# A change to a kernel

A Trainium2 kernel in raw Bass for eight cores. Each change is traced through the code before it is run; then its result is given, and at the end why.

## The inputs

From the reference program:

~~~python
kernel_name = 'mk_sandwich_d1_jaxref_1024_971cbe'
def setup_inputs(seed: int = 0):
    np.random.seed(seed)
    _w = jnp.asarray
    def _L0_attn_setup():
        import jax, jax.numpy as jnp
        import numpy as np
        B, N, D_IN, D_OUT = (4, 2048, 1024, 1024)
        key = jax.random.key(seed)
        k = jax.random.split(key, 6)
        x = jax.random.normal(k[0], (B, N, D_IN), dtype=jnp.float32)
        sc_in = 1.0 / np.sqrt(D_IN)
        sc_out = 1.0 / np.sqrt(D_OUT)
        W_spin = jax.random.uniform(k[1], (D_OUT, D_IN), jnp.float32, -sc_in, sc_in)
        b_spin = jax.random.uniform(k[2], (D_OUT,), jnp.float32, -sc_in, sc_in)
        W_global = jax.random.uniform(k[3], (D_OUT, D_OUT), jnp.float32, -sc_out, sc_out)
        W_J = jax.random.uniform(k[4], (D_OUT, D_OUT), jnp.float32, -sc_out, sc_out)
        beta = jnp.ones((1,), dtype=jnp.float32)
        return {'x': x, 'W_spin': W_spin, 'b_spin': b_spin, 'W_global': W_global, 'W_J': W_J, 'beta': beta}
    _L0_attn_in = _L0_attn_setup()
    def _L0_ffn_setup():
        import jax, jax.numpy as jnp
        import numpy as np
        DIM = 1024
        HIDDEN = 3072
        SCALE = 1.0 / 127.0
        def _dequant(w_int, dtype):
            return w_int.astype(dtype) * jnp.asarray(SCALE, dtype)
        key = jax.random.key(seed)
        k_x, k_g, k_u, k_d = jax.random.split(key, 4)
        x = jax.random.normal(k_x, (4, 2048, DIM), dtype=jnp.float32)
        w_gate = jax.random.randint(k_g, (HIDDEN, DIM), -127, 128, dtype=jnp.int32)
        w_up = jax.random.randint(k_u, (HIDDEN, DIM), -127, 128, dtype=jnp.int32)
        w_down = jax.random.randint(k_d, (DIM, HIDDEN), -127, 128, dtype=jnp.int32)
        return {'x': x, 'w_gate': w_gate, 'w_up': w_up, 'w_down': w_down}
    _L0_ffn_in = _L0_ffn_setup()
    _d = {
        "L0_attn_x": _L0_attn_in["x"],
        "L0_attn_W_spin": _L0_attn_in["W_spin"],
        "L0_attn_b_spin": _L0_attn_in["b_spin"],
        "L0_attn_W_global": _L0_attn_in["W_global"],
        "L0_attn_W_J": _L0_attn_in["W_J"],
        "L0_attn_beta": _L0_attn_in["beta"],
        "L0_ffn_w_gate": _L0_ffn_in["w_gate"],
        "L0_ffn_w_up": _L0_ffn_in["w_up"],
        "L0_ffn_w_down": _L0_ffn_in["w_down"],
    }
    _x0 = _d["L0_attn_x"]
    _d["L0_attn_x"] = jax.random.normal(jax.random.fold_in(jax.random.key(seed), 1), (4, 4096, 1024), dtype=_x0.dtype)
    del _x0
    return _d
~~~

## The kernel

This version passes the check below.

~~~python
import numpy as np
from contextlib import ExitStack
import concourse.bass as bass
import concourse.mybir as mybir
from concourse.bass_utils import run_bass_kernel_spmd
F32 = mybir.dt.float32
BF16 = mybir.dt.bfloat16
I32 = mybir.dt.int32
AF = mybir.ActivationFunctionType
ALU = mybir.AluOpType
AX = mybir.AxisListType
P = 128
N = 4096
T = 2048
D = 1024
H = 3072
KC = D // P
HC = H // P
NT = N // P
NQ = T // P
NBLK = N // 512
EPS = 1e-5
INV32 = 1.0 / 32.0
INV127 = 1.0 / 127.0
RSQRT_MAGIC = float(0x5F3759DF)
KB = 1024
XSLOTS = 8
XAHEAD = 6
PHASE_A = ([("s", 0, 0), ("s", 1, 0), ("s", 0, 1), ("s", 1, 1)]
           + [(kind, b, h) for kind, b in
              [("e", 0), ("e", 1), ("s", 2), ("s", 3), ("s", 4), ("e", 2),
               ("s", 5), ("s", 6), ("s", 7), ("e", 3)] for h in range(2)])
DONE = {(kind, b): 4 * pos + 4 for pos, (kind, b, h) in enumerate(PHASE_A)
        if h == 1}
N_GRP = 4 * len(PHASE_A)
NPT = 8
SCALED_BY = "dpapdaad"
UNITS = ([(0, 0), (0, 1), (0, 2), (1, 0), (1, 1), (1, 2), (0, 3), (1, 3)]
         + [(hb, tb) for hb in range(2, HC) for tb in range(4)])
N_UNIT = len(UNITS)
LAST_UNIT = {hb: max(n for n, u in enumerate(UNITS) if u[0] == hb)
             for hb in range(HC)}
def build_program():
    nc = bass.Bass("TRN2", target_bir_lowering=False)
    x_d = nc.dram_tensor("x", [N, D], F32, kind="ExternalInput").ap()
    wspT_d = nc.dram_tensor("wspT", [D, D], F32, kind="ExternalInput").ap()
    wjT_d = nc.dram_tensor("wjT", [D, D], F32, kind="ExternalInput").ap()
    wglT_d = nc.dram_tensor("wglT", [D, D], F32, kind="ExternalInput").ap()
    bcol_d = nc.dram_tensor("b_col", [P, KC], F32, kind="ExternalInput").ap()
    beta_d = nc.dram_tensor("beta_col", [P, 1], F32, kind="ExternalInput").ap()
    wg_d = nc.dram_tensor("wg", [HC, P, KC, P], I32, kind="ExternalInput").ap()
    wu_d = nc.dram_tensor("wu", [HC, P, KC, P], I32, kind="ExternalInput").ap()
    wdT_d = nc.dram_tensor("wdT", [H, D], I32, kind="ExternalInput").ap()
    out_d = nc.dram_tensor("out", [T, D], F32, kind="ExternalOutput").ap()
    x1_d = nc.dram_tensor("x1_sc", [T, D], F32, kind="ExternalOutput").ap()
    x_t = x_d.rearrange("(k p) d -> k p d", p=P)
    x1_t = x1_d.rearrange("(k p) d -> k p d", p=P)
    out_t = out_d.rearrange("(k p) d -> k p d", p=P)
    wsp_r = wspT_d.rearrange("(j p) d -> p j d", p=P)
    wj_r = wjT_d.rearrange("(j p) d -> p j d", p=P)
    wgl_r = wglT_d.rearrange("(j p) d -> p j d", p=P)
    wd_r = wdT_d.rearrange("(c p) d -> p c d", p=P)
    ctx = ExitStack()
    with ctx:
        def sem(name):
            return ctx.enter_context(nc.semaphore(name))
        def sems(name, n):
            return [sem(f"{name}{i}") for i in range(n)]
        d_x = sems("d_x", XSLOTS)
        d_wa = sems("d_wa", KC)
        d_wb = sems("d_wb", 4)
        d_wj = sems("d_wj", 4)
        d_wgl = sem("d_wgl")
        d_small = sem("d_small")
        d_xnT = sems("d_xnT", XSLOTS)
        d_stok = sems("d_stok", 4)
        d_pT = sems("d_pT", 4)
        d_xn2T = sem("d_xn2T")
        d_xr = sems("d_xr", 2)
        d_x1st = sems("d_x1st", 2)
        d_gu = sems("d_gu", 3)
        d_wd = sem("d_wd")
        d_x1ld = sems("d_x1ld", 4)
        d_out = sems("d_out", 4)
        v_seq = sem("v_seq")
        l_id = sem("l_id")
        v_var0 = sem("v_var0")
        v_rb0 = sem("v_rb0")
        v_xn = sem("v_xn")
        v_mf = sem("v_mf")
        v_g = sem("v_g")
        v_sev = sem("v_sev")
        v_nmax = sem("v_nmax")
        v_z = sem("v_z")
        v_x1 = sem("v_x1")
        v_xn2 = sem("v_xn2")
        v_h = sem("v_h")
        v_var4 = sem("v_var4")
        v_o = sem("v_o")
        a_warm = sem("a_warm")
        a_sd0 = sem("a_sd0")
        a_xn = sem("a_xn")
        l_xn = sem("l_xn")
        a_xnT = sem("a_xnT")
        a_ev = sem("a_ev")
        a_exp = sem("a_exp")
        a_tanh = sem("a_tanh")
        a_silu = sem("a_silu")
        a_sd4 = sem("a_sd4")
        a_out = sem("a_out")
        p_tr = sem("p_tr")
        p_grp = sem("p_grp")
        p_g = sem("p_g")
        p_qk = sem("p_qk")
        p_pv = sem("p_pv")
        p_gate = sem("p_gate")
        p_up = sem("p_up")
        p_dn = sem("p_dn")
        l_sg = sem("l_sg")
        base = (nc.sbuf_base + 31) // 32 * 32
        def at(name, shape, dt, off):
            return nc.alloc_sbuf_tensor_at(name, shape, dt, offset=base + off)
        eT = at("eT", [P, KC, T], BF16, 0)
        xn2T = at("xn2T", [P, KC, T], BF16, 0)
        s_FM = at("s_FM", [P, KC, N], BF16, 32 * KB)
        s_tok = at("s_tok", [P, NT, D], BF16, 96 * KB)
        xs = at("xs", [P, XSLOTS, D], F32, 96 * KB)
        xn = at("xn", [P, XSLOTS, D], BF16, 128 * KB)
        xnT = [at("xnT_0", [P, KC, 512], BF16, 144 * KB),
               at("xnT_1", [P, KC, 512], BF16, 152 * KB),
               at("xnT_2", [P, KC, 512], BF16, 192 * KB)]
        wjT = at("wjT_sb", [P, KC, D], BF16, 160 * KB)
        wspT = at("wspT_sb", [P, KC, D], BF16, 176 * KB)
        wglT = at("wglT_sb", [P, KC, D], BF16, 176 * KB)
        S_sb = at("S_sb", [P, 4, 1024], F32, 160 * KB)
        pT = at("pT", [P, NT, P], BF16, 176 * KB)
        sg = at("sg", [P, D], F32, 184 * KB)
        g_bc = at("g_bc", [P, D], F32, 188 * KB)
        xr = at("xr", [P, 2, D], F32, 192 * KB)
        a_bf = at("a_bf", [P, D], BF16, 200 * KB)
        mf_bc = at("mf_bc", [P, KC, P], BF16, 200 * KB)
        xn2 = at("xn2", [P, D], BF16, 202 * KB)
        ident = at("ident", [P, P], BF16, 202 * KB)
        wgu = at("wgu", [P, 3, 2, KC, P], BF16, 32 * KB)
        silu_b = at("silu_b", [P, 2, 512], F32, 44 * KB)
        h_act = at("h_act", [P, HC, T], BF16, 48 * KB)
        wdT = at("wdT_sb", [P, HC, D], BF16, 144 * KB)
        x1b = at("x1b", [P, 4, D], F32, 0)
        ob = at("ob", [P, 4, D], F32, 16 * KB)
        so = [204 * KB]
        def small(name, n):
            t = at(name, [P, n], F32, so[0])
            so[0] += (4 * n + 31) // 32 * 32
            return t
        b_col = small("b_col_sb", KC)
        beta_col = small("beta_sb", 1)
        eps_col = small("eps_col", 1)
        st6 = small("st6", 48)
        mv0 = small("mv0", 2 * NPT)
        mv = small("mv", 8)
        nw = small("nw", 12)
        sd0 = small("sd0", NPT)
        ri0 = small("ri0", NPT)
        nb0 = small("nb0", NPT)
        racc = small("racc", KC * NBLK)
        mf = small("mf", KC)
        mx = small("mx", 8)
        nmx = small("nmx", 2)
        rs = small("rs", 8)
        rtot = small("rtot", 2)
        rinv = small("rinv", 2)
        c1 = small("c1", NQ)
        mv4 = small("mv4", 4)
        sd4 = small("sd4", 2)
        r4 = small("r4", 2)
        nm4 = small("nm4", 2)
        c4 = small("c4", 2)
        assert base + so[0] <= nc.sbuf_usable_end
        ps = ctx.enter_context(nc.psum_tensor("ps", [P, 8, 512], F32))
        def bank(i):
            return ps[:, i, :]
        def bank2(i):
            return ps[:, i:i + 2, :].rearrange("p a f -> p (a f)")
        def tbank(i):
            return ps[:, i, :].bitcast(BF16)
        def p_view(q):
            return S_sb[:, q, :].bitcast(BF16)[:, 0:1024]
        def scaled(k):
            e = SCALED_BY[k]
            return ({"d": v_xn, "a": a_xn, "p": l_xn}[e],
                    SCALED_BY[:k + 1].count(e))
        ND0 = SCALED_BY.count("d")
        def pv_bank(t):
            return 6 if t < NQ - 1 else 2
        block = ctx.enter_context(nc.Block())
        def sync_prog(sp):
            def xn_transpose(k):
                b = k // 4
                sp.wait_ge(v_xn, ND0 + k - NPT + 1)
                if b >= 3:
                    sp.wait_ge(p_grp, DONE[("s", b - 3)])
                sp.dma_start_transpose(
                    out=xnT[b % 3][:, :, (k % 4) * P:(k % 4 + 1) * P],
                    in_=xn[:, k % XSLOTS, :]).then_inc(d_xnT[k % XSLOTS], 16)
            def x_load(k):
                old = k - XSLOTS
                if old >= NPT:
                    sp.wait_ge(v_xn, ND0 + old - NPT + 1)
                else:
                    sp.wait_ge(*scaled(old))
                sp.dma_start(out=xs[:, k % XSLOTS, :], in_=x_t[k]
                             ).then_inc(d_x[k % XSLOTS], 16)
            sp.wait_ge(d_wj[1], 16)
            for k in range(NPT, NPT + XAHEAD):
                x_load(k)
            for k in range(NPT, NT):
                xn_transpose(k)
                if k + XAHEAD < NT:
                    x_load(k + XAHEAD)
            for g in range(4):
                sp.wait_ge(a_ev, DONE[("s", 2 * g + 1)])
                if g == 0:
                    sp.wait_ge(v_xn, ND0 + NT - NPT)
                    sp.wait_ge(a_xn, SCALED_BY.count("a"))
                    sp.wait_ge(l_xn, SCALED_BY.count("p"))
                if g == 2:
                    sp.wait_ge(p_tr, NPT)
                    for i in range(XSLOTS):
                        sp.wait_ge(d_xnT[i], 16 * (NT // XSLOTS - 1))
                if g == 3:
                    sp.wait_ge(p_grp, DONE[("s", 7)])
                for j in range(KC):
                    sp.dma_start_transpose(
                        out=s_tok[:, 8 * g:8 * g + 8, j * P:(j + 1) * P],
                        in_=s_FM[:, j, g * 1024:(g + 1) * 1024]
                        ).then_inc(d_stok[g], 16)
            for t in range(NQ + 2):
                u = t - 2
                for q in range(4):
                    if t < NQ:
                        sp.wait_ge(a_exp, 4 * t + q + 1)
                        if t == 0:
                            sp.wait_ge(p_g, 1)
                        else:
                            sp.wait_ge(p_pv, 4 * (t - 1) + q + 1)
                        sp.dma_start_transpose(
                            out=pT[:, 8 * q:8 * q + 8, :], in_=p_view(q)
                            ).then_inc(d_pT[q], 16)
                    if q == 1 and u >= 0:
                        sp.wait_ge(v_xn2, u + 1)
                        sp.wait_ge(p_qk, 4 * (u + 1))
                        sp.dma_start_transpose(
                            out=xn2T[:, :, u * P:(u + 1) * P], in_=xn2[:]
                            ).then_inc(d_xn2T, 16)
            def x1_load(t):
                if t < 4:
                    sp.wait_ge(p_up, N_UNIT)
                    sp.wait_ge(d_x1st[t % 2], 16 * (NQ // 2))
                else:
                    sp.wait_ge(v_o, t - 3)
                sp.dma_start(out=x1b[:, t % 4, :], in_=x1_t[t]
                             ).then_inc(d_x1ld[t % 4], 16)
            for t in range(4):
                x1_load(t)
            for t in range(NQ):
                if t + 4 < NQ:
                    x1_load(t + 4)
                if t < NQ - 1:
                    sp.wait_ge(a_out, t + 1)
                    sp.dma_start(out=out_t[t], in_=ob[:, t % 4, :]
                                 ).then_inc(d_out[t % 4], 16)
            for nb in range(2):
                sp.wait_ge(a_out, NQ + nb)
                sp.dma_start(out=out_t[NQ - 1][:, nb * 512:(nb + 1) * 512],
                             in_=ob[:, 3, nb * 512:(nb + 1) * 512]
                             ).then_inc(d_out[3], 16)
            for i in range(4):
                sp.wait_ge(d_out[i], 16 * (NQ // 4) + (16 if i == 3 else 0))
            for i in range(2):
                sp.wait_ge(d_x1st[i], 16 * (NQ // 2))
        def pool_prog(gp):
            gp.dma_start(out=b_col[:], in_=bcol_d).then_inc(d_small, 16)
            gp.dma_start(out=beta_col[:], in_=beta_d).then_inc(d_small, 16)
            gp.memset(ident[:], 1.0).then_inc(l_id, 1)
            gp.wait_ge(l_id, 1)
            gp.affine_select(out=ident[:], in_=ident[:], pattern=[[-1, P]],
                             compare_op=ALU.is_equal, fill=0.0, base=0,
                             channel_multiplier=1).then_inc(l_id, 1)
            for k in range(NPT):
                if SCALED_BY[k] == "p":
                    gp.wait_ge(v_rb0, k + 1)
                    gp.tensor_scalar(out=xn[:, k, :], in0=xs[:, k, :],
                                     scalar1=mv0[:, 2 * k:2 * k + 1],
                                     scalar2=ri0[:, k:k + 1],
                                     op0=ALU.subtract, op1=ALU.mult
                                     ).then_inc(l_xn, 1)
            gp.wait_ge(d_x[6], 16)
            for j in range(KC):
                gp.dma_start(out=wspT[:, j, 0:512], in_=wsp_r[:, j, 0:512]
                             ).then_inc(d_wa[j], 16)
            for i in range(4):
                gp.dma_start(out=wspT[:, 2 * i:2 * i + 2, 512:1024],
                             in_=wsp_r[:, 2 * i:2 * i + 2, 512:1024]
                             ).then_inc(d_wb[i], 16)
            for i in range(4):
                gp.dma_start(out=wjT[:, 2 * i:2 * i + 2, :],
                             in_=wj_r[:, 2 * i:2 * i + 2, :]
                             ).then_inc(d_wj[i], 16)
            gp.wait_ge(p_grp, DONE[("s", 7)])
            for i in range(4):
                gp.dma_start(out=wglT[:, 2 * i:2 * i + 2, :],
                             in_=wgl_r[:, 2 * i:2 * i + 2, :]
                             ).then_inc(d_wgl, 16)
            for t in range(2):
                gp.dma_start(out=xr[:, t, :], in_=x_t[t]).then_inc(d_xr[t], 16)
            gp.wait_ge(v_g, 1)
            for t in range(1, NQ + 2):
                if t - 1 < NQ:
                    gp.wait_ge(d_stok[(t - 1) // 8], 128)
                    if t >= 2:
                        gp.wait_ge(a_tanh, t - 1)
                    gp.tensor_tensor(out=sg[:], in0=s_tok[:, t - 1, :],
                                     in1=g_bc[:], op=ALU.add
                                     ).then_inc(l_sg, 1)
                if t == NQ:
                    gp.wait_ge(p_qk, 4 * NQ)
                    gp.wait_ge(d_pT[3], 16 * NQ)
                    for hb in range(3):
                        gp.dma_start(out=wgu[:, hb, 0], in_=wg_d[hb]
                                     ).then_inc(d_gu[hb], 16)
                        gp.dma_start(out=wgu[:, hb, 1], in_=wu_d[hb]
                                     ).then_inc(d_gu[hb], 16)
                u = t - 2
                if u >= 0:
                    gp.wait_ge(v_x1, u + 1)
                    gp.dma_start(out=x1_t[u], in_=xr[:, u % 2, :]
                                 ).then_inc(d_x1st[u % 2], 16)
                    if t < NQ:
                        gp.wait_ge(d_x1st[t % 2], 16 * (t // 2))
                        gp.wait_ge(v_xn2, u + 1)
                        gp.dma_start(out=xr[:, t % 2, :], in_=x_t[t]
                                     ).then_inc(d_xr[t % 2], 16)
            gp.wait_ge(a_tanh, NQ)
            for hb in range(3, HC):
                gp.wait_ge(p_up, LAST_UNIT[hb - 3] + 1)
                gp.dma_start(out=wgu[:, hb % 3, 0], in_=wg_d[hb]
                             ).then_inc(d_gu[hb % 3], 16)
                gp.dma_start(out=wgu[:, hb % 3, 1], in_=wu_d[hb]
                             ).then_inc(d_gu[hb % 3], 16)
                if 6 <= hb < 18 and hb % 2 == 0:
                    i = (hb - 6) // 2
                    gp.dma_start(out=wdT[:, 4 * i:4 * i + 4, :],
                                 in_=wd_r[:, 4 * i:4 * i + 4, :]
                                 ).then_inc(d_wd, 16)
        def pe_prog(pe):
            def tile_transposes(k):
                pe.wait_ge(*scaled(k))
                for j in range(KC):
                    tr = pe.transpose(tbank(k)[:, j * P:(j + 1) * P],
                                      xn[:, k, j * P:(j + 1) * P], ident[:])
                tr.then_inc(p_tr, 1)
            pe.wait_ge(l_id, 2)
            for k in range(4):
                tile_transposes(k)
            for pos, (kind, b, h) in enumerate(PHASE_A):
                w = wspT if kind == "s" else wjT
                b0 = 4 * (pos % 2)
                def moving(i):
                    if kind == "s":
                        return xnT[b % 3][:, i, :]
                    return s_FM[:, i, b * 512:(b + 1) * 512]
                if kind == "s" and b < 2:
                    pe.wait_ge(a_xnT, 4 * b + 4)
                elif kind == "s":
                    for k in range(4 * b, 4 * b + 4):
                        pe.wait_ge(d_xnT[k % XSLOTS], 16 * (k // XSLOTS))
                else:
                    pe.wait_ge(a_ev, DONE[("s", b)])
                if (kind, b, h) in (("s", 0, 0), ("s", 0, 1), ("e", 0, 0)):
                    if pos >= 2:
                        pe.wait_ge(a_ev, 4 * (pos - 1))
                    for i in range(KC):
                        if kind == "s" and h == 0:
                            pe.wait_ge(d_wa[i], 16)
                        elif kind == "s":
                            pe.wait_ge(d_wb[i // 2], 16)
                        else:
                            pe.wait_ge(d_wj[i // 2], 16)
                        for c in range(4):
                            o = (4 * h + c) * P
                            mm = pe.matmul(bank(b0 + c), w[:, i, o:o + P],
                                           moving(i), start=(i == 0),
                                           stop=(i == KC - 1))
                            if i == KC - 1:
                                mm.then_inc(p_grp, 1)
                        if pos == 0 and i < 4:
                            tile_transposes(4 + i)
                    continue
                for c in range(4):
                    o = (4 * h + c) * P
                    if pos >= 2:
                        pe.wait_ge(a_ev, 4 * (pos - 2) + c + 1)
                    for i in range(KC):
                        mm = pe.matmul(bank(b0 + c), w[:, i, o:o + P],
                                       moving(i), start=(i == 0),
                                       stop=(i == KC - 1))
                    mm.then_inc(p_grp, 1)
            def scores(t):
                for q in range(4):
                    n = 4 * t + q
                    slot = n % 3
                    if n < 3:
                        pe.wait_ge(a_ev, N_GRP - 8 + 2 * slot + 2)
                    else:
                        pe.wait_ge(v_sev, n - 2)
                    for half in range(2):
                        m0 = q * 1024 + half * 512
                        for j in range(KC):
                            mm = pe.matmul(bank(2 * slot + half),
                                           eT[:, j, t * P:(t + 1) * P],
                                           s_FM[:, j, m0:m0 + 512],
                                           start=(j == 0), stop=(j == KC - 1))
                    mm.then_inc(p_qk, 1)
            def values(t):
                for q in range(4):
                    if t == 0:
                        pe.wait_ge(d_stok[q], 128)
                        if q == 0:
                            pe.wait_ge(v_g, 1)
                    elif q == 0 and t < NQ - 1:
                        pe.wait_ge(v_z, t)
                    elif q == 0:
                        pe.wait_ge(v_sev, 4 * NQ)
                    pe.wait_ge(d_pT[q], 16 * (t + 1))
                    for nb in range(2):
                        for m in range(8 * q, 8 * q + 8):
                            mm = pe.matmul(bank(pv_bank(t) + nb), pT[:, m, :],
                                           s_tok[:, m, nb * 512:(nb + 1) * 512],
                                           start=(m == 0), stop=(m == NT - 1))
                    mm.then_inc(p_pv, 1)
            scores(0)
            pe.wait_ge(d_wgl, 64)
            pe.wait_ge(v_mf, 1)
            pe.wait_ge(a_ev, N_GRP)
            for nb in range(2):
                for j in range(KC):
                    mm = pe.matmul(bank(6 + nb), mf_bc[:, j, :],
                                   wglT[:, j, nb * 512:(nb + 1) * 512],
                                   start=(j == 0), stop=(j == KC - 1))
            mm.then_inc(p_g, 1)
            for t in range(1, NQ):
                scores(t)
                values(t - 1)
            values(NQ - 1)
            for n, (hb, tb) in enumerate(UNITS):
                pe.wait_ge(d_gu[hb % 3], 32 * (hb // 3 + 1))
                pe.wait_ge(d_xn2T, 16 * (4 * tb + 4))
                if n < 2:
                    pe.wait_ge(v_sev, 4 * NQ)
                elif n < 4:
                    pe.wait_ge(v_z, NQ)
                else:
                    pe.wait_ge(a_silu, n - 3)
                for j in range(KC):
                    mm = pe.matmul(bank(n % 4), wgu[:, hb % 3, 0, j, :],
                                   xn2T[:, j, tb * 512:(tb + 1) * 512],
                                   start=(j == 0), stop=(j == KC - 1))
                mm.then_inc(p_gate, 1)
                if n >= 4:
                    pe.wait_ge(v_h, n - 3)
                for j in range(KC):
                    mm = pe.matmul(bank(4 + n % 4), wgu[:, hb % 3, 1, j, :],
                                   xn2T[:, j, tb * 512:(tb + 1) * 512],
                                   start=(j == 0), stop=(j == KC - 1))
                mm.then_inc(p_up, 1)
            pe.wait_ge(d_wd, 16 * 6)
            for t in range(NQ):
                slot = t % 4
                if t % 4 == 0:
                    pe.wait_ge(v_h, N_UNIT - 4 + t // 4 + 1)
                if t == 0:
                    pe.wait_ge(a_silu, N_UNIT - 2)
                elif t == 1:
                    pe.wait_ge(a_silu, N_UNIT)
                elif t == 2:
                    pe.wait_ge(v_h, N_UNIT - 2)
                elif t == 3:
                    pe.wait_ge(v_h, N_UNIT)
                else:
                    pe.wait_ge(v_o, t - 3)
                for nb in range(2):
                    for c in range(HC):
                        mm = pe.matmul(bank(2 * slot + nb),
                                       h_act[:, c, t * P:(t + 1) * P],
                                       wdT[:, c, nb * 512:(nb + 1) * 512],
                                       start=(c == 0), stop=(c == HC - 1))
                    mm.then_inc(p_dn, 1)
        def act_prog(s):
            for k in range(XSLOTS):
                s.dma_start(out=xs[:, k, :], in_=x_t[k]).then_inc(d_x[k], 16)
            s.wait_ge(v_seq, 1)
            s.activation(out=sd0[:, 0:1], in_=eps_col[:], func=AF.Sqrt
                         ).then_inc(a_warm, 1)
            s.wait_ge(a_warm, 1)
            def xnT_copy(k):
                s.wait_ge(p_tr, k + 1)
                s.copy(out=xnT[k // 4][:, :, (k % 4) * P:(k % 4 + 1) * P],
                       in_=tbank(k).rearrange("p (j f) -> p j f", f=P)
                       ).then_inc(a_xnT, 1)
            for k in range(NPT):
                s.wait_ge(v_var0, k + 1)
                s.activation(out=sd0[:, k:k + 1], in_=mv0[:, 2 * k + 1:2 * k + 2],
                             func=AF.Sqrt, bias=eps_col[:]).then_inc(a_sd0, 1)
                if SCALED_BY[k] == "a":
                    s.wait_ge(v_rb0, k + 1)
                    s.activation(out=xn[:, k, :], in_=xs[:, k, :],
                                 func=AF.Identity, bias=nb0[:, k:k + 1],
                                 scale=ri0[:, k:k + 1]).then_inc(a_xn, 1)
                if k >= 1:
                    xnT_copy(k - 1)
            xnT_copy(NPT - 1)
            s.wait_ge(d_small, 32)
            for pos, (kind, b, h) in enumerate(PHASE_A):
                for c4_ in range(4):
                    c = 4 * h + c4_
                    src = bank(4 * (pos % 2) + c4_)
                    s.wait_ge(p_grp, 4 * pos + c4_ + 1)
                    if kind == "s":
                        s.activation(out=s_FM[:, c, b * 512:(b + 1) * 512],
                                     in_=src, func=AF.Identity,
                                     bias=b_col[:, c:c + 1], scale=1.0,
                                     accum_out=racc[:, c * NBLK + b:
                                                    c * NBLK + b + 1]
                                     ).then_inc(a_ev, 1)
                    else:
                        s.copy(out=eT[:, c, b * 512:(b + 1) * 512],
                               in_=src).then_inc(a_ev, 1)
            for t in range(NQ + 2):
                u = t - 2
                if u >= 0:
                    s.wait_ge(v_z, u + 1)
                    if u >= 1:
                        s.wait_ge(v_x1, u)
                    s.activation(out=a_bf[:], in_=sg[:], func=AF.Tanh,
                                 scale=beta_col[:]).then_inc(a_tanh, 1)
                if t < NQ:
                    s.wait_ge(v_nmax, t + 1)
                    for q in range(4):
                        s.activation(out=p_view(q), in_=S_sb[:, q, :],
                                     func=AF.Exp,
                                     bias=nmx[:, t % 2:t % 2 + 1], scale=1.0,
                                     accum_out=rs[:, 4 * (t % 2) + q:
                                                  4 * (t % 2) + q + 1]
                                     ).then_inc(a_exp, 1)
            for n in range(N_UNIT):
                s.wait_ge(p_gate, n + 1)
                if n == 0:
                    s.wait_ge(p_qk, 4 * NQ)
                if n >= 2:
                    s.wait_ge(v_h, n - 1)
                s.activation(out=silu_b[:, n % 2, :], in_=bank(n % 4),
                             func=AF.Silu).then_inc(a_silu, 1)
            for t in range(NQ):
                par = t % 2
                s.wait_ge(v_var4, t + 1)
                if t >= 2:
                    s.wait_ge(v_o, t - 1)
                s.activation(out=sd4[:, par:par + 1],
                             in_=mv4[:, 2 * par + 1:2 * par + 2],
                             func=AF.Sqrt, bias=eps_col[:]).then_inc(a_sd4, 1)
                parts = [(0, 1024)] if t < NQ - 1 else [(0, 512), (512, 1024)]
                for i, (f0, f1) in enumerate(parts):
                    s.wait_ge(v_o, t + i + 1)
                    s.activation(out=ob[:, t % 4, f0:f1],
                                 in_=ob[:, t % 4, f0:f1], func=AF.Identity,
                                 bias=c4[:, par:par + 1], scale=1.0
                                 ).then_inc(a_out, 1)
        def vec_prog(v):
            seq = [0]
            def mark(i):
                i.then_inc(v_seq, 1)
                seq[0] += 1
            def settle():
                v.wait_ge(v_seq, seq[0])
            def rsqrt(y, var, m, sq):
                w, yi, wi = nw[:, 0:sq], y.bitcast(I32), None
                h = nw[:, 4:4 + sq]
                mark(v.tensor_scalar(out=w, in0=var, scalar1=EPS, scalar2=m,
                                     op0=ALU.add, op1=ALU.mult))
                settle()
                wi = w.bitcast(I32)
                mark(v.tensor_scalar(out=yi, in0=wi, scalar1=1, scalar2=None,
                                     op0=ALU.logical_shift_right))
                settle()
                mark(v.tensor_scalar(out=yi, in0=yi, scalar1=-1.0,
                                     scalar2=RSQRT_MAGIC, op0=ALU.mult,
                                     op1=ALU.add))
                settle()
                for _ in range(3):
                    mark(v.tensor_tensor(out=h, in0=y, in1=y, op=ALU.mult))
                    settle()
                    mark(v.scalar_tensor_tensor(out=h, in0=h, scalar=-0.5,
                                                in1=w, op0=ALU.mult,
                                                op1=ALU.mult))
                    settle()
                    mark(v.scalar_tensor_tensor(out=y, in0=h, scalar=1.5,
                                                in1=y, op0=ALU.add,
                                                op1=ALU.mult))
                    settle()
            mark(v.memset(eps_col[:], EPS))
            def stats0(k):
                o = 12 * (k % 4)
                v.wait_ge(d_x[k], 16)
                v.bn_stats(out=st6[:, o:o + 6], in_=xs[:, k, 0:512])
                mark(v.bn_stats(out=st6[:, o + 6:o + 12],
                                in_=xs[:, k, 512:1024]))
                settle()
                v.bn_aggr(out=mv0[:, 2 * k:2 * k + 2],
                          in_=st6[:, o:o + 12]).then_inc(v_var0, 1)
            def scale0(k):
                v.wait_ge(a_sd0, k + 1)
                mark(v.reciprocal(out=ri0[:, k:k + 1], in_=sd0[:, k:k + 1]))
                settle()
                v.scalar_tensor_tensor(out=nb0[:, k:k + 1],
                                       in0=mv0[:, 2 * k:2 * k + 1],
                                       scalar=-1.0, in1=ri0[:, k:k + 1],
                                       op0=ALU.mult, op1=ALU.mult
                                       ).then_inc(v_rb0, 1)
                if SCALED_BY[k] == "d":
                    v.tensor_scalar(out=xn[:, k, :], in0=xs[:, k, :],
                                    scalar1=mv0[:, 2 * k:2 * k + 1],
                                    scalar2=ri0[:, k:k + 1],
                                    op0=ALU.subtract, op1=ALU.mult
                                    ).then_inc(v_xn, 1)
            stats0(0)
            for k in range(1, NPT):
                stats0(k)
                scale0(k - 1)
            scale0(NPT - 1)
            v.wait_ge(v_var0, NPT)
            for b in range(NPT // 4, NBLK):
                for i in range(4):
                    k = 4 * b + i
                    slot = k % XSLOTS
                    v.wait_ge(d_x[slot], 16 * (k // XSLOTS + 1))
                    v.bn_stats(out=st6[:, 12 * i:12 * i + 6],
                               in_=xs[:, slot, 0:512])
                    mark(v.bn_stats(out=st6[:, 12 * i + 6:12 * i + 12],
                                    in_=xs[:, slot, 512:1024]))
                    settle()
                    mark(v.bn_aggr(out=mv[:, 2 * i:2 * i + 2],
                                   in_=st6[:, 12 * i:12 * i + 12]))
                settle()
                var = mv[:].rearrange("p (i c) -> p i c", c=2)[:, :, 1]
                rsqrt(nw[:, 8:12], var, 1.0, 4)
                for i in range(4):
                    k = 4 * b + i
                    slot = k % XSLOTS
                    if k < 2 * XSLOTS:
                        v.wait_ge(p_tr, slot + 1)
                    else:
                        v.wait_ge(d_xnT[slot], 16 * (k // XSLOTS - 1))
                    v.tensor_scalar(out=xn[:, slot, :], in0=xs[:, slot, :],
                                    scalar1=mv[:, 2 * i:2 * i + 1],
                                    scalar2=nw[:, 8 + i:9 + i],
                                    op0=ALU.subtract, op1=ALU.mult
                                    ).then_inc(v_xn, 1)
                v.wait_ge(v_xn, ND0 + 4 * b + 4 - NPT)
            v.wait_ge(a_ev, DONE[("s", 7)])
            mark(v.tensor_reduce(
                out=mf[:], in_=racc[:].rearrange("p (c b) -> p c b", b=NBLK),
                op=ALU.add, axis=AX.X))
            settle()
            v.tensor_scalar(out=mf_bc[:],
                            in0=mf[:].unsqueeze(2).to_broadcast([P, KC, P]),
                            scalar1=1.0 / N, scalar2=None, op0=ALU.mult
                            ).then_inc(v_mf, 1)
            def scores_out(t, q):
                n = 4 * t + q
                v.wait_ge(p_qk, n + 1)
                if t >= 1:
                    v.wait_ge(d_pT[q], 16 * t)
                v.tensor_scalar(out=S_sb[:, q, :], in0=bank2(2 * (n % 3)),
                                scalar1=INV32, scalar2=None, op0=ALU.mult,
                                op1=ALU.max,
                                accum_out=mx[:, 4 * (t % 2) + q:
                                             4 * (t % 2) + q + 1]
                                ).then_inc(v_sev, 1)
            def row_max(t):
                v.wait_ge(v_sev, 4 * t + 4)
                v.tensor_reduce(out=nmx[:, t % 2:t % 2 + 1],
                                in_=mx[:, 4 * (t % 2):4 * (t % 2) + 4],
                                op=ALU.max, axis=AX.X, negate=True
                                ).then_inc(v_nmax, 1)
            def row_sum(t):
                c = slice(t % 2, t % 2 + 1)
                v.wait_ge(a_exp, 4 * t + 4)
                mark(v.tensor_reduce(out=rtot[:, c],
                                     in_=rs[:, 4 * (t % 2):4 * (t % 2) + 4],
                                     op=ALU.add, axis=AX.X))
                settle()
                mark(v.reciprocal(out=rinv[:, c], in_=rtot[:, c]))
            def field(u):
                settle()
                v.wait_ge(p_pv, 4 * u + 4)
                v.wait_ge(l_sg, u + 1)
                v.scalar_tensor_tensor(out=sg[:], in0=bank2(pv_bank(u)),
                                       scalar=rinv[:, u % 2:u % 2 + 1],
                                       in1=sg[:], op0=ALU.mult, op1=ALU.add
                                       ).then_inc(v_z, 1)
            def stats(src, o):
                v.bn_stats(out=st6[:, o:o + 6], in_=src[:, 0:512])
                mark(v.bn_stats(out=st6[:, o + 6:o + 12],
                                in_=src[:, 512:1024]))
                settle()
                mark(v.bn_aggr(out=mv[:, o // 6:o // 6 + 2],
                               in_=st6[:, o:o + 12]))
                settle()
            def ln1_stats(u):
                v.wait_ge(a_tanh, u + 1)
                stats(a_bf, 0)
            def ln1_apply(u):
                rsqrt(nw[:, 8:9], mv[:, 1:2], 1.0, 1)
                v.wait_ge(d_xr[u % 2], 16 * (u // 2 + 1))
                v.scalar_tensor_tensor(out=xr[:, u % 2, :], in0=a_bf[:],
                                       scalar=nw[:, 8:9],
                                       in1=xr[:, u % 2, :],
                                       op0=ALU.mult, op1=ALU.add
                                       ).then_inc(v_x1, 1)
                mark(v.scalar_tensor_tensor(out=c1[:, u:u + 1],
                                            in0=mv[:, 0:1], scalar=-1.0,
                                            in1=nw[:, 8:9], op0=ALU.mult,
                                            op1=ALU.mult))
            def ln2_stats(u):
                v.wait_ge(v_x1, u + 1)
                stats(xr[:, u % 2, :], 12)
            def ln2_apply(u):
                rsqrt(nw[:, 9:10], mv[:, 3:4], 127.0 * 127.0, 1)
                if u >= 1:
                    v.wait_ge(d_xn2T, 16 * u)
                v.tensor_scalar(out=xn2[:], in0=xr[:, u % 2, :],
                                scalar1=mv[:, 2:3], scalar2=nw[:, 9:10],
                                op0=ALU.subtract, op1=ALU.mult
                                ).then_inc(v_xn2, 1)
            def h_mul(n):
                hb, tb = UNITS[n]
                v.wait_ge(a_silu, n + 1)
                v.wait_ge(p_up, n + 1)
                v.scalar_tensor_tensor(
                    out=h_act[:, hb, tb * 512:(tb + 1) * 512],
                    in0=silu_b[:, n % 2, :], scalar=INV127,
                    in1=bank(4 + n % 4), op0=ALU.mult, op1=ALU.mult
                    ).then_inc(v_h, 1)
            for t in range(NQ + 1):
                u = t - 2
                if u >= 0:
                    field(u)
                if t < NQ:
                    scores_out(t, 0)
                if u >= 0:
                    ln1_stats(u)
                if t < NQ:
                    scores_out(t, 1)
                if u >= 0:
                    ln1_apply(u)
                if t < NQ:
                    scores_out(t, 2)
                if u >= 0:
                    ln2_stats(u)
                if t < NQ:
                    scores_out(t, 3)
                    row_max(t)
                if t == 0:
                    v.wait_ge(p_g, 1)
                    v.tensor_copy(out=g_bc[:], in_=bank2(6)).then_inc(v_g, 1)
                if u >= 0:
                    ln2_apply(u)
                if t < NQ:
                    row_sum(t)
            u = NQ - 1
            field(u)
            ln1_stats(u)
            ln1_apply(u)
            h_mul(0)
            ln2_stats(u)
            h_mul(1)
            ln2_apply(u)
            for n in range(2, N_UNIT):
                h_mul(n)
            for t in range(NQ):
                par = t % 2
                slot = t % 4
                o = 24 * par
                v.wait_ge(p_dn, 2 * t + 1)
                v.bn_stats(out=st6[:, o:o + 6], in_=bank(2 * slot))
                v.wait_ge(p_dn, 2 * t + 2)
                mark(v.bn_stats(out=st6[:, o + 6:o + 12],
                                in_=bank(2 * slot + 1)))
                settle()
                v.bn_aggr(out=mv4[:, 2 * par:2 * par + 2],
                          in_=st6[:, o:o + 12]).then_inc(v_var4, 1)
                v.wait_ge(v_var4, t + 1)
                mark(v.tensor_scalar(out=nm4[:, par:par + 1],
                                     in0=mv4[:, 2 * par:2 * par + 1],
                                     scalar1=-1.0, scalar2=None,
                                     op0=ALU.mult))
                v.wait_ge(a_sd4, t + 1)
                mark(v.reciprocal(out=r4[:, par:par + 1],
                                  in_=sd4[:, par:par + 1]))
                settle()
                if t >= 2:
                    v.wait_ge(a_out, t - 1)
                mark(v.scalar_tensor_tensor(out=c4[:, par:par + 1],
                                            in0=r4[:, par:par + 1],
                                            scalar=nm4[:, par:par + 1],
                                            in1=c1[:, t:t + 1],
                                            op0=ALU.mult, op1=ALU.add))
                settle()
                v.wait_ge(d_x1ld[slot], 16 * (t // 4 + 1))
                if t >= 4:
                    v.wait_ge(d_out[slot], 16 * (t // 4))
                parts = [(0, 1024)] if t < NQ - 1 else [(0, 512), (512, 1024)]
                for f0, f1 in parts:
                    v.scalar_tensor_tensor(out=ob[:, slot, f0:f1],
                                           in0=bank2(2 * slot)[:, f0:f1],
                                           scalar=r4[:, par:par + 1],
                                           in1=x1b[:, slot, f0:f1],
                                           op0=ALU.mult, op1=ALU.add
                                           ).then_inc(v_o, 1)
        block.sync(sync_prog)
        block.gpsimd(pool_prog)
        block.tensor(pe_prog)
        block.scalar(act_prog)
        block.vector(vec_prog)
    return nc
_NC_CACHE = None
def _get_nc():
    global _NC_CACHE
    if _NC_CACHE is None:
        _NC_CACHE = build_program()
    return _NC_CACHE
def kernel(L0_attn_x, L0_attn_W_spin, L0_attn_b_spin, L0_attn_W_global,
           L0_attn_W_J, L0_attn_beta, L0_ffn_w_gate, L0_ffn_w_up,
           L0_ffn_w_down):
    x = np.asarray(L0_attn_x, np.float32)
    wsp = np.asarray(L0_attn_W_spin, np.float32)
    bsp = np.asarray(L0_attn_b_spin, np.float32)
    wgl = np.asarray(L0_attn_W_global, np.float32)
    wj = np.asarray(L0_attn_W_J, np.float32)
    beta = np.asarray(L0_attn_beta, np.float32).reshape(-1)[0]
    wg = np.asarray(L0_ffn_w_gate, np.int32)
    wu = np.asarray(L0_ffn_w_up, np.int32)
    wd = np.asarray(L0_ffn_w_down, np.int32)
    wspT = np.ascontiguousarray(wsp.T)
    wjT = np.ascontiguousarray(wj.T)
    wglT = np.ascontiguousarray(wgl.T)
    wg_l = np.ascontiguousarray(
        wg.reshape(HC, P, KC, P).transpose(0, 3, 2, 1))
    wu_l = np.ascontiguousarray(
        wu.reshape(HC, P, KC, P).transpose(0, 3, 2, 1))
    wdT = np.ascontiguousarray(wd.T)
    b_col = np.ascontiguousarray(bsp.reshape(KC, P).T)
    beta_col = np.full((P, 1), beta, np.float32)
    in_maps = []
    for c in range(8):
        b, h = c // 2, c % 2
        xp = np.ascontiguousarray(
            np.concatenate([x[b, h * T:(h + 1) * T],
                            x[b, (1 - h) * T:(2 - h) * T]], 0))
        in_maps.append({
            "x": xp, "wspT": wspT, "wjT": wjT, "wglT": wglT,
            "b_col": b_col, "beta_col": beta_col,
            "wg": wg_l, "wu": wu_l, "wdT": wdT,
        })
    nc = _get_nc()
    res = run_bass_kernel_spmd(nc, in_maps, core_ids=list(range(8)))
    out = np.empty((4, N, D), np.float32)
    for c in range(8):
        b, h = c // 2, c % 2
        out[b, h * T:(h + 1) * T] = res.results[c]["out"]
    return out
~~~

## The check

Each version is built for the chip and then run in the instruction-level simulator with its race detector on. The run must end, and the outputs must be finite and agree with the reference within bounds. A version can fail by a data race, a semaphore race, a deadlock, NaN or inf, wrong values, a read of memory that it has not written, or a refusal by the build. The simulator fills memory that was never written with NaN and refuses most reads of bytes that still belong to an earlier tile. The race detector takes semaphore waits and drains, with what follows from them, as order. Queue order serves between TensorE's matmuls and transposes, except in the row-tile case below; on another engine it does not order a compute instruction's write after an earlier compute instruction's read, whatever the distance. It also counts as data races, when nothing orders them, two engines on one PSUM bank and 32-partition quadrant, reads included; two matmuls from different row tiles of one tiling mode into one bank and quadrant; and two Pool instructions in which different Q7 cores both read or both write the same 16 partitions, the cores being counted from each operand's start partition. A wait on an engine's compute instruction covers its earlier compute instructions. Most reads of SBUF or PSUM bytes last written under another tensor's name are refused, padding included.

## Change 1, to the kernel above

~~~diff
--- before.py
+++ after.py
@@ -34,7 +34,7 @@
         if h == 1}
 N_GRP = 4 * len(PHASE_A)
 NPT = 8
-SCALED_BY = "dpapdaad"
+SCALED_BY = "dadaadad"
 UNITS = ([(0, 0), (0, 1), (0, 2), (1, 0), (1, 1), (1, 2), (0, 3), (1, 3)]
          + [(hb, tb) for hb in range(2, HC) for tb in range(4)])
 N_UNIT = len(UNITS)
@@ -96,11 +96,12 @@
         v_xn2 = sem("v_xn2")
         v_h = sem("v_h")
         v_var4 = sem("v_var4")
+        v_c4 = sem("v_c4")
         v_o = sem("v_o")
+        a_h2 = sem("a_h2")
         a_warm = sem("a_warm")
         a_sd0 = sem("a_sd0")
         a_xn = sem("a_xn")
-        l_xn = sem("l_xn")
         a_xnT = sem("a_xnT")
         a_ev = sem("a_ev")
         a_exp = sem("a_exp")
@@ -187,8 +188,7 @@
             return S_sb[:, q, :].bitcast(BF16)[:, 0:1024]
         def scaled(k):
             e = SCALED_BY[k]
-            return ({"d": v_xn, "a": a_xn, "p": l_xn}[e],
-                    SCALED_BY[:k + 1].count(e))
+            return ({"d": v_xn, "a": a_xn}[e], SCALED_BY[:k + 1].count(e))
         ND0 = SCALED_BY.count("d")
         def pv_bank(t):
             return 6 if t < NQ - 1 else 2
@@ -222,7 +222,6 @@
                 if g == 0:
                     sp.wait_ge(v_xn, ND0 + NT - NPT)
                     sp.wait_ge(a_xn, SCALED_BY.count("a"))
-                    sp.wait_ge(l_xn, SCALED_BY.count("p"))
                 if g == 2:
                     sp.wait_ge(p_tr, NPT)
                     for i in range(XSLOTS):
@@ -269,11 +268,9 @@
                     sp.wait_ge(a_out, t + 1)
                     sp.dma_start(out=out_t[t], in_=ob[:, t % 4, :]
                                  ).then_inc(d_out[t % 4], 16)
-            for nb in range(2):
-                sp.wait_ge(a_out, NQ + nb)
-                sp.dma_start(out=out_t[NQ - 1][:, nb * 512:(nb + 1) * 512],
-                             in_=ob[:, 3, nb * 512:(nb + 1) * 512]
-                             ).then_inc(d_out[3], 16)
+            sp.wait_ge(v_o, NQ + 1)
+            sp.dma_start(out=out_t[NQ - 1][:, 512:D], in_=ob[:, 3, 512:D]
+                         ).then_inc(d_out[3], 16)
             for i in range(4):
                 sp.wait_ge(d_out[i], 16 * (NQ // 4) + (16 if i == 3 else 0))
             for i in range(2):
@@ -286,15 +283,7 @@
             gp.affine_select(out=ident[:], in_=ident[:], pattern=[[-1, P]],
                              compare_op=ALU.is_equal, fill=0.0, base=0,
                              channel_multiplier=1).then_inc(l_id, 1)
-            for k in range(NPT):
-                if SCALED_BY[k] == "p":
-                    gp.wait_ge(v_rb0, k + 1)
-                    gp.tensor_scalar(out=xn[:, k, :], in0=xs[:, k, :],
-                                     scalar1=mv0[:, 2 * k:2 * k + 1],
-                                     scalar2=ri0[:, k:k + 1],
-                                     op0=ALU.subtract, op1=ALU.mult
-                                     ).then_inc(l_xn, 1)
-            gp.wait_ge(d_x[6], 16)
+            gp.wait_ge(d_x[4], 16)
             for j in range(KC):
                 gp.dma_start(out=wspT[:, j, 0:512], in_=wsp_r[:, j, 0:512]
                              ).then_inc(d_wa[j], 16)
@@ -507,10 +496,15 @@
                 s.copy(out=xnT[k // 4][:, :, (k % 4) * P:(k % 4 + 1) * P],
                        in_=tbank(k).rearrange("p (j f) -> p j f", f=P)
                        ).then_inc(a_xnT, 1)
+            def sqrt0(k):
+                s.wait_ge(v_var0, k + 1)
+                s.activation(out=sd0[:, k:k + 1],
+                             in_=mv0[:, 2 * k + 1:2 * k + 2],
+                             func=AF.Sqrt, bias=eps_col[:]).then_inc(a_sd0, 1)
+            sqrt0(0)
             for k in range(NPT):
-                s.wait_ge(v_var0, k + 1)
-                s.activation(out=sd0[:, k:k + 1], in_=mv0[:, 2 * k + 1:2 * k + 2],
-                             func=AF.Sqrt, bias=eps_col[:]).then_inc(a_sd0, 1)
+                if k + 1 < NPT:
+                    sqrt0(k + 1)
                 if SCALED_BY[k] == "a":
                     s.wait_ge(v_rb0, k + 1)
                     s.activation(out=xn[:, k, :], in_=xs[:, k, :],
@@ -568,13 +562,20 @@
                 s.activation(out=sd4[:, par:par + 1],
                              in_=mv4[:, 2 * par + 1:2 * par + 2],
                              func=AF.Sqrt, bias=eps_col[:]).then_inc(a_sd4, 1)
-                parts = [(0, 1024)] if t < NQ - 1 else [(0, 512), (512, 1024)]
-                for i, (f0, f1) in enumerate(parts):
-                    s.wait_ge(v_o, t + i + 1)
-                    s.activation(out=ob[:, t % 4, f0:f1],
-                                 in_=ob[:, t % 4, f0:f1], func=AF.Identity,
-                                 bias=c4[:, par:par + 1], scale=1.0
-                                 ).then_inc(a_out, 1)
+                f1 = D if t < NQ - 1 else 512
+                s.wait_ge(v_c4, t + 1)
+                if t == NQ - 1:
+                    s.wait_ge(d_out[3], 16 * (NQ // 4 - 1))
+                    s.activation(out=ob[:, 3, 512:D], in_=bank(7),
+                                 func=AF.Identity, bias=c4[:, par:par + 1],
+                                 scale=r4[:, par:par + 1]).then_inc(a_h2, 1)
+                s.wait_ge(v_o, t + 1)
+                s.activation(out=ob[:, t % 4, 0:f1], in_=ob[:, t % 4, 0:f1],
+                             func=AF.Identity, bias=c4[:, par:par + 1],
+                             scale=1.0).then_inc(a_out, 1)
+            s.wait_ge(a_out, NQ)
+            s.dma_start(out=out_t[NQ - 1][:, 0:512], in_=ob[:, 3, 0:512]
+                        ).then_inc(d_out[3], 16)
         def vec_prog(v):
             seq = [0]
             def mark(i):
@@ -810,23 +811,25 @@
                 settle()
                 if t >= 2:
                     v.wait_ge(a_out, t - 1)
-                mark(v.scalar_tensor_tensor(out=c4[:, par:par + 1],
-                                            in0=r4[:, par:par + 1],
-                                            scalar=nm4[:, par:par + 1],
-                                            in1=c1[:, t:t + 1],
-                                            op0=ALU.mult, op1=ALU.add))
-                settle()
+                v.scalar_tensor_tensor(out=c4[:, par:par + 1],
+                                       in0=r4[:, par:par + 1],
+                                       scalar=nm4[:, par:par + 1],
+                                       in1=c1[:, t:t + 1], op0=ALU.mult,
+                                       op1=ALU.add).then_inc(v_c4, 1)
                 v.wait_ge(d_x1ld[slot], 16 * (t // 4 + 1))
                 if t >= 4:
                     v.wait_ge(d_out[slot], 16 * (t // 4))
-                parts = [(0, 1024)] if t < NQ - 1 else [(0, 512), (512, 1024)]
-                for f0, f1 in parts:
-                    v.scalar_tensor_tensor(out=ob[:, slot, f0:f1],
-                                           in0=bank2(2 * slot)[:, f0:f1],
-                                           scalar=r4[:, par:par + 1],
-                                           in1=x1b[:, slot, f0:f1],
-                                           op0=ALU.mult, op1=ALU.add
-                                           ).then_inc(v_o, 1)
+                f1 = D if t < NQ - 1 else 512
+                v.scalar_tensor_tensor(out=ob[:, slot, 0:f1],
+                                       in0=bank2(2 * slot)[:, 0:f1],
+                                       scalar=r4[:, par:par + 1],
+                                       in1=x1b[:, slot, 0:f1],
+                                       op0=ALU.mult, op1=ALU.add
+                                       ).then_inc(v_o, 1)
+            v.wait_ge(a_h2, 1)
+            v.tensor_tensor(out=ob[:, 3, 512:D], in0=ob[:, 3, 512:D],
+                            in1=x1b[:, 3, 512:D], op=ALU.add
+                            ).then_inc(v_o, 1)
         block.sync(sync_prog)
         block.gpsimd(pool_prog)
         block.tensor(pe_prog)
~~~

### Trace

1. Hunks in diff order.
 - `SCALED_BY` becomes "dadaadad": d at 0, 2, 5, 7 and a at 1, 3, 4, 6.
 - Semaphores: `v_c4` and `a_h2` are added; `l_xn` is removed.
 - `scaled` loses its "p" entry, and SP's g == 0 block loses its `l_xn` wait.
 - SP's last store becomes one half, columns 512:1024 of `ob[:, 3]`, after `v_o` 17.
 - Pool loses its scaling loop, and its gate moves from `d_x[6]` to `d_x[4]`.
 - ACT issues `sqrt0(k + 1)` ahead of tile k's scaling.
 - ACT's tail waits `v_c4`, and at t = 15 reads bank 7 into `ob[:, 3, 512:D]`, then stores the first half itself.
 - DVE's c4 op increments `v_c4` in place of `mark` and `settle`. Its last output op covers 512 columns, and a `tensor_tensor` adds x1b to the rest.

2. Counts. ND0 goes from 3 to 4 and the a count from 3 to 4. `scaled(0..7)` gives v_xn 1, a_xn 1, v_xn 2, a_xn 2, a_xn 3, v_xn 3, a_xn 4, v_xn 4. `xn_transpose(8)` waits v_xn 5, the first increment of block b = 2. DVE's end-of-block wait at b = 2 is 4 + 8 + 4 - 8 = 8. Both agree with four increments in `scale0` and one per later tile.

3. Do any xs or xn accesses lose order with `l_xn` gone? No Pool instruction reads xs, mv0 or ri0 any more. `x_load(8 + k)` waits `scaled(k)`. For an ACT tile that follows v_rb0, hence the DVE `bn_stats` reads too. s_tok group 0 lies over xs slots 0 to 3 (96 to 112 KB) and waits v_xn 4 + 24 and a_xn 4, which covers every scaler. Group 2 lies over xn and waits p_tr 8 plus the transposes. DVE's rewrite of xn slot 1 waits p_tr 2, and PE reached that after a_xn 1. Closed.

4. Is the new Pool gate unambiguous? `gp.wait_ge(d_x[4], 16)` is met by ACT's load of tile 4. The second increment comes from `x_load(12)`, which SP issues only after `sp.wait_ge(d_wj[1], 16)`. That DMA is issued by Pool after the gate, so the later increment is ordered behind the wait. wspT's bytes (176 to 192 KB) belong to nothing else yet.

5. Can the advanced square roots deadlock? ACT issues sqrt0(0), then at k = 0 sqrt0(1), which waits v_var0 2. DVE runs stats0(0), stats0(1), then scale0(0), so v_var0 2 arrives without any ACT result. At k = 1, sqrt0(2) needs stats0(2), which comes after scale0(0), whose a_sd0 1 is already issued. Scaling tile 1 then waits v_rb0 2, from scale0(1), which needs a_sd0 2, also earlier in ACT's queue.
 - Middle trip k = 4: sqrt0(5), scaling of tile 4 on v_rb0 5, then `xnT_copy(3)` on p_tr 4. PE transposes tiles 0 to 3 before waiting a_xnT 4, so no cycle.
 - k = 5: `xnT_copy(4)` needs p_tr 5, which PE makes after the i = 0 matmuls. Those need a_xnT 4 and d_wa[0], both available.
 - k = 7: no sqrt0(8), then copies 6 and 7. All close.

6. Operands of the early phase. `sd0[:, 0:1]` is written by the warm-up and again by sqrt0(0) after a_warm. nb0 and ri0 are complete at v_rb0, since ri0 is settled before it. st6's slot for k is reused from k - 4. By then DVE has waited a_sd0 for scale0(k - 2), which ACT made after v_var0 k - 1, covering that aggregation read.

7. PSUM in the early phase. Tile k transposes into bank k. Position 0 uses banks 0 to 3 after a_xnT 4, and position 1 uses banks 4 to 7 after a_xnT 8. Moving the square roots alters no bank access.

8. Tail, DVE without `settle` after c4. Does `nm4` at trip t overwrite what the c4 op of t - 2 reads? Before that write DVE executes `v.wait_ge(v_var4, t + 1)`, on its own later instruction, which covers its earlier ones, the c4 op included. `r4` at t is written after a_sd4 t + 1, which ACT makes after v_o t - 1; that covers the output op of t - 2. `c4` at t waits a_out t - 1, ACT's reader at t - 2. The output op reads r4 (settled), not c4, so it needs no settle. The c4 inputs nm4 and r4 were both marked and settled.

9. Tail, ACT at t = 0: v_var4 1, sqrt, v_c4 1, v_o 1, output. DVE at t = 0 needs only a_sd4 1 from ACT. At t = 7 DVE waits a_out 6, and ACT made that at its trip 5 from v_c4 6 and v_o 6. At t = 15 DVE waits a_out 14 and ACT waits v_o 14. No cycle.

10. Trip 15: slot 3, banks 6 and 7, par 1. ACT waits v_c4 16, then d_out[3] 48. Stores of t = 3, 7, 11 give exactly 48. It reads `bank(7)` with r4 and c4 as [P,1] operands. An ACTIVATE takes per-partition scale and bias, and ScalarE may read PSUM, by the Trainium skill's ScalarE and PSUM pages. DVE's `bn_stats` of bank 7 was settled earlier and v_c4 covers it. At the same time DVE reads `bank2(6)[:, 0:512]`, which is bank 6 alone, so no two engines meet on a bank. PE is finished: DVE waited p_dn 32.

11. Bytes of ob slot 3. ACT writes columns 512:1024 while DVE writes 0:512: disjoint. Both are behind d_out[3] 48, the last reader of the slot. DVE then waits a_h2 1 and adds `x1b[:, 3, 512:D]`, loaded under d_x1ld[3] 64, in place with identical input and output range. The result is r4·y + c4 + x1, the same sum in another order. Every ob byte is last written under the name ob.

12. Stores. SP waits v_o 17, only the `tensor_tensor`'s count. ACT waits a_out 16, its own output, then stores columns 0:512. Do the two increments of d_out[3] confuse a wait? The DVE and ACT waits at 48 precede both new DMAs: v_o 17 follows both waits, and a_out 16 follows v_o 16 and ACT's own wait. The final wait is 64 + 16 = 80, the sum of five stores, so no subset meets it. `sp.wait_ge(a_out, t + 1)` runs only to 15, while a_out now ends at 16; no wait for 17 is left.

13. Other v_o users: PE waits up to v_o 12 and `x1_load` up to v_o 12, both met as before. v_c4 and a_h2 are single-engine semaphores with increasing waits. One net semaphore is added, and no SBUF.

14. The riskiest access is ACT's read of bank 7 beside DVE's work. It is closed by `s.wait_ge(v_c4, t + 1)` and by DVE's last operation being cut to bank 6. Next is the shared d_out[3], closed by the full count of 80. No fault was found in either half of the change, so the forecast is a pass.

Verdict before the run: it passes the check (chance of passing: 92 in 100).

### Result

The version passed the check. It also gave the right result on a Trainium2 chip.

## Why change 1 passed

A near version failed with a data race:

~~~text
RaceCondition: Single-core race (core 0)
WRITE(ob_69) without proper synchronization with prior op READ(ob_69) that updates d_out3 to 48, but this WRITE only waited on d_out3 >= 32. The prior op is SDMA packets on HWDGE queue of SP (qSPDynamicHW) engines 0,1,2,3,4,5,6,7,8,9,10,11,12,13,14,15 (#187 on engine 0).
Prior Instruction I-560 :  SP DMACopy out=[dt.float32@out_set+1441792:[[1024, 128], [1, 1024]]] in=[dt.float32@ob_69_set+3072:[[4096, 128], [1, 1024]]] queue=qSPDynamicHW mode=Copy oob_is_err=True cce_op=AluOpType.bypass single_packet=False ant_dge_precooked=True  update:S[d_out3]+=16
[cut]
~~~

From that version to this one:

~~~diff
--- before.py
+++ after.py
@@ -564,6 +564,7 @@
                              func=AF.Sqrt, bias=eps_col[:]).then_inc(a_sd4, 1)
                 f1 = D if t < NQ - 1 else 512
+                s.wait_ge(v_c4, t + 1)
                 if t == NQ - 1:
-                    s.wait_ge(v_c4, NQ)
+                    s.wait_ge(d_out[3], 16 * (NQ // 4 - 1))
                     s.activation(out=ob[:, 3, 512:D], in_=bank(7),
                                  func=AF.Identity, bias=c4[:, par:par + 1],
~~~

The delicate access is ACT's early write of `ob[:, 3, 512:D]` at t = 15. The store of t = 11 reads the same slot. DVE does wait for that store, but its `v.wait_ge(d_out[slot], 16 * (t // 4))`, which is 48 at t = 15, stands after the c4 operation that increments `v_c4`. A wait on `v_c4` 16 therefore carries only DVE's earlier slot-3 wait, at t = 11, which is 32.

The near version had `s.wait_ge(v_c4, NQ)` before the write and no wait of ACT's own on `d_out[3]`. Its message says the same: the store I-560 "updates d_out3 to 48, but this WRITE only waited on d_out3 >= 32". I-560 reads `ob` at offset 3072, slot 3. Its output offset 1441792 is 11 × 128 × 1024, tile 11. The message cuts off the writer's id, but every other write of slot 3 after that store stands behind DVE's wait for 48, so the writer is the ACT activation, the line that the differing hunk guards.

Here `s.wait_ge(d_out[3], 16 * (NQ // 4 - 1))` asks for 48, the sum over the stores of t = 3, 7 and 11. The DMA page's rule decides it: only the full count means that a DMA has finished. The `v_c4` wait, moved out of the `if`, still orders r4, c4 and DVE's earlier read of bank 7 before ACT's read.

The trace in hindsight. The forecast was right. Steps 10 and 11 decided it: step 10 sets ACT's wait at 48 against the stores of t = 3, 7 and 11, and step 11 puts both writers of slot 3 behind it. Step 14 ranks bank 7 as the riskiest access, while the near version failed on the `ob` bytes; the closing line for those bytes is nevertheless in step 10. The pass settles in the simulator the step 5 doubt about a deadlock, the step 8 doubt about the dropped `settle`, and the step 12 doubt about the shared d_out[3]. The chip run separately gave the right result. No step rested on a line left out.

To carry over. When a write into a rotating output buffer moves to another engine and earlier than the old writer, check that the new engine waits for the buffer's last store, either itself or through a semaphore incremented after such a wait. A semaphore incremented before the old writer's store wait does not carry that wait.
